# Transformer forward pass with Taylor, feed-forward, masked-attention and decay-attention phases

A Trainium2 kernel in raw Bass, and a series of changes to it. Each change is traced through the code, then its result is given.

The sync queue loads weight pieces of 1024 columns into five slots of `RAW`, and each piece is split into a rounded part `WH` and a remainder `WL`; `w_in`, `w_hi` and `w_ready` count the loads of each slot. TensorE projects activations into two alternating `pj` banks and two `ou` banks, with `pj_full`/`pj_done` and `ou_full`/`x_done` counting fills and releases. The phases taylor, ffn, l0x, l0f, l1a, l1x and l1f follow one another with layer norms between most of them. The helper `halves` runs the first steps of one half batch beside the last steps of the half before it. ScalarE, VectorE and Pool each run their own program, and only semaphore counts order them.

## The inputs

The reference program's inputs, by name, type and shape:

~~~text
x: float32 [8, 128, 512]
ctx_4096: float32 [8, 128, 512]
fside_Bx32xSxS2_0: float32 [8, 32, 128, 128]
mask_BxSxS2_bk0: bool [8, 128, 128]
L0_attn_up_w: float32 [128, 512]
L0_attn_gate_w: float32 [128, 512]
L0_attn_local_point: float32 [128]
L0_attn_local_approx_output: float32 [512, 128]
L0_attn_fuse_weight: float32 [512, 128, 6]
L0_attn_discount_factor: float32 [6]
L0_attn_ffn_gate_w: float32 [1248, 512]
L0_attn_ffn_up_w: float32 [1248, 512]
L0_attn_ffn_down_w: float32 [512, 1248]
L0_xattn_Wq: float32 [512, 4096]
L0_xattn_Wk: float32 [512, 4096]
L0_xattn_Wv: float32 [512, 4096]
L0_xattn_Wo: float32 [4096, 512]
L0_ffn_W_org: float32 [512, 512]
L0_ffn_lora_down: float32 [8, 512, 64]
L0_ffn_lora_up: float32 [8, 64, 512]
L0_ffn_lora_keys: float32 [8, 128]
L0_ffn_Wq: float32 [128, 512]
L1_attn_qkv_w: float32 [12288, 512]
L1_attn_out_w: float32 [512, 4096]
L1_attn_gate_w: float32 [4096, 512]
L1_attn_norm_w: float32 [4096]
L1_xattn_Wq: float32 [512, 512]
L1_xattn_Wk: float32 [512, 128]
L1_xattn_Wv: float32 [512, 128]
L1_xattn_Wo: float32 [512, 512]
L1_ffn_weight_q3: int8 [8192, 12]
L1_ffn_weight_norm: float32 [8192, 1]
L1_ffn_bias: float32 [512]
~~~

## The kernel

This version passes the check below. Parts that the changes do not touch are left out, as marked.

~~~python
import numpy as np
import concourse.bass as bass
from concourse import mybir
from contextlib import ExitStack
FP32 = mybir.dt.float32
F32R = mybir.dt.float32r
I32 = mybir.dt.int32
U8 = mybir.dt.uint8
ACT = mybir.ActivationFunctionType
ALU = mybir.AluOpType
AX = mybir.AxisListType
P = 128
B, S, D = 8, 128, 512
T = B * S
KC = D // P
HALF = T // 2
HB = B // 2
NSLOT, PIECE = 5, 1024
TAYLOR = 7
FG = 5
FPAD = FG * 256
HG = 16
E, R = 8, 64
KVH, GQ, HD = 8, 4, 16
EPS = 1e-5
MASKED = 1e30
PJ_PER = dict(ln=B, taylor=4, ffn=FG * 8, l0x=HG * 16, l0f=8, l1a=HG * 20, l1xv=4, l1x=4 * KC, l1f=4)
PJ_ORDER = ["ln0", "taylor", "ffn", "ln1", "l0x", "ln2", "l0f", "ln3", "l1a", "ln4", "l1xv", "l1x", "l1f", "ln5"]
OU_PER = dict(taylor=B, ffn=FG * B, l0x=HG * B, l0f=2 * B, l1a=HG * B, l1x=B, l1f=B)
OU_ORDER = ["taylor", "ffn", "l0x", "l0f", "l1a", "l1x", "l1f"]
CONSTS_IN = ["identity", "local_point", "discount", "bias", "lora_keys", "lora_wq", "expert_rows", "norm_w",
             "one", "block_mask", "q3", "q3_norm"]
FFN_STEPS = [("F", 0), ("F", 1), ("O", 0), ("F", 2), ("O", 1), ("F", 3), ("O", 2), ("O", 3)]
# ... lines 34 to 38 left out
def halves(engine, groups, half):
    last = groups - 1
    half((0, 0), None)
    with engine.Fori(0, last) as i:
        half((i, 1), (i, 0))
        half((i + 1, 0), (i, 1))
    half((last, 1), (last, 0))
    half(None, (last, 1))
# ... lines 47 to 57 left out
PJ = starts(PJ_ORDER, PJ_PER)
HI = starts(PJ_ORDER, {k: v if k in ("ln", "l1x", "l1f") else 2 if k == "l1xv" else 0 for k, v in PJ_PER.items()})
OU = starts(OU_ORDER, OU_PER)
SC = dict(l0x=0, l1a=HG * B, l1x=2 * HG * B)
PV = dict(l0x=0, l1a=HG * B, l1x=2 * HG * B)
TP = dict(l0x=0, l1x=HG * B)
SLOT = dict(
# ... lines 65 to 73 left out
def build(nc, a):
    ctx = ExitStack()
    with ctx:
        def sb(name, shape, dt=FP32):
            return ctx.enter_context(nc.sbuf_tensor(name, shape, dt))
        def psum(name):
            return ctx.enter_context(nc.psum_tensor(name, [P, 512], FP32))
        def sem(name):
            return ctx.enter_context(nc.semaphore(name))
        RAW = sb("raw", [P, NSLOT, PIECE])
        WH = sb("w_hi", [P, NSLOT, PIECE], F32R)
        WL = sb("w_lo", [P, NSLOT, PIECE], F32R)
        X = sb("x", [P, B, D])
        XTH = sb("xt_hi", [P, KC, T], F32R)
        XTL = sb("xt_lo", [P, KC, T], F32R)
        with ExitStack() as shared:
            Y = shared.enter_context(nc.sbuf_tensor("y", [P, B, D], FP32))
            SQ = shared.enter_context(nc.sbuf_tensor("sumsq", [P, B, 256], FP32))
            G = shared.enter_context(nc.sbuf_tensor("gate", [P, 2, 512], FP32))
            F = shared.enter_context(nc.sbuf_tensor("silu", [P, 2, 512], FP32))
        CH = sb("ctx_hi", [P, KC, T], F32R)
        CL = sb("ctx_lo", [P, KC, T], F32R)
        NA = 3840
        with ExitStack() as shared:
            QK = shared.enter_context(nc.sbuf_tensor("queries_keys", [P, 4, 512], FP32))
            VT = shared.enter_context(nc.sbuf_tensor("values", [P, HB, 256], FP32))
            TA = shared.enter_context(nc.sbuf_tensor("probs_turned", [P, 2, 256], FP32))
        AH = sb("act_hi", [P, NA], F32R)
        AL = sb("act_lo", [P, NA], F32R)
        with ExitStack() as shared:
            FS = shared.enter_context(nc.sbuf_tensor("side", [P, 2, HB, 2, S], FP32))
        KXH = sb("keys_hi", [P, 2, 512], F32R)
        KXL = sb("keys_lo", [P, 2, 512], F32R)
        with ExitStack() as shared:
            M = shared.enter_context(nc.sbuf_tensor("mask_bias", [P, B, S], FP32))
            MI = shared.enter_context(nc.sbuf_tensor("mask_int", [P, B, S // 4], I32))
            QI = shared.enter_context(nc.sbuf_tensor("q3_int", [P, 4, 64, 3], I32))
        VP = sb("values_padded", [P, 2, PIECE], F32R)
        PR = sb("probs", [P, 2, 512])
        DT = sb("decay", [P, 256])
        IDN = sb("identity", [P, P])
        BIAS = sb("bias", [P, D])
        Q3 = sb("q3_packed", [P, 4, 16 * 3], I32)
        QN = sb("q3_norm", [P, 4, 16])
        QT = sb("q3_tmp", [P, 4, 64], I32)
        QU = sb("q3_tmp2", [P, 4, 64], I32)
        QN2 = sb("q3_norm2", [P, 64])
        ST = sb("bn_stats", [P, B, 6])
        MV = sb("bn_mean_var", [P, B, 2])
        VE = sb("var_eps", [P, B])
        SD = sb("std", [P, B])
        RS = sb("rstd", [P, B])
        LP = sb("local_point", [P, 1])
        DC = sb("discount", [P, 6])
        CE = sb("coef_exp", [P, 6])
        MX = sb("row_max", [P, 4, 4])
        NM = sb("neg_max", [P, 4, 4])
        SU = sb("row_sum", [P, 4, 2])
        SM = sb("row_sum_min", [P, 2])
        RC = sb("row_recip", [P, 8])
        KEYS = sb("lora_keys", [P, E])
        LQ = sb("lora_wq", [P, KC, P])
        SEL = sb("expert_rows", [E, KC, P])
        XM = sb("x_sum", [P, KC, B])
        XM2 = sb("x_sum_lo", [P, KC, B])
        XM3 = sb("x_sum_all", [P, KC, B])
        LQT = sb("lora_q", [P, B])
        LS = sb("lora_exp", [B, E])
        LSM = sb("lora_stats", [B, 4])
        LCO = sb("lora_coef", [B, E])
        LCT = sb("lora_coef_t", [E, B])
        LCR = sb("lora_coef_rows", [P, KC, B])
        NW = sb("norm_w", [P, 2 * HG])
        ONE = sb("one", [P, 1])
        BM = sb("block_mask", [P, GQ])
        SS = sb("mean_sq", [P, B])
        SSD = sb("mean_sq_std", [P, B])
        YR = sb("y_scale", [P, B])
# ... lines 152 to 173 left out
            ("ce_ready", "ta_d", "ta_k", "ta_t", "ta_hi", "ta_lo"))
        ff_sg, ff_hi, ff_lo = (sem(n) for n in ("ff_sg", "ff_hi", "ff_lo"))
        m_ready, fm_ready = sem("m_ready"), [sem("fm_ready0"), sem("fm_ready1")]
        sx_nm, sx_exp, sx_sm, sx_rc, sx_pn = (sem(n) for n in ("sx_nm", "sx_exp", "sx_sm", "sx_rc", "sx_pn"))
        lf_sum, lf_pe, lf_v, lf_a, lf_hi, lf_lo = (sem(n) for n in
            ("lf_sum", "lf_pe", "lf_v", "lf_a", "lf_hi", "lf_lo"))
        y_zero, la_sg, la_gt, la_sqa, la_gfhi, la_gflo = (
            sem(n) for n in ("y_zero", "la_sg", "la_gt", "la_sqa", "la_gfhi", "la_gflo"))
        la_ss, la_v, la_a, la_y = sem("la_ss"), sem("la_v"), sem("la_a"), sem("la_y")
        pads_zero, pad_ready, on_done, lx_pn = (sem(n) for n in ("pads_zero", "pad_ready", "on_done", "lx_pn"))
        kr_full, kr_hi, kr_lo, kx_ready, lx_max, lx_nm, lx_exp, lx_rc, lx_on = (sem(n) for n in
            ("kr_full", "kr_hi", "kr_lo", "kx_ready", "lx_max", "lx_nm", "lx_exp", "lx_rc", "lx_on"))
        dq, w_deq, bias_added = sem("dq"), sem("w_deq"), sem("bias_added")
        def f32(ap):
            return ap.bitcast(FP32)
        def wslot(t, s, cols):
            return t[:, s, :].rearrange("p (c n) -> p c n", n=cols)
        def wpair(t, s, cols):
            return t[:, s:s + 2, :].rearrange("p s (c n) -> p (s c) n", n=cols)
        def heads_of(which, h, j):
            return QK[:, 2 * which + h, j * S:(j + 1) * S]
        def tile_b(t):
            return t[:, 3584:3840]
        def grp(t, m):
            return t[:, m * 512:(m + 1) * 512]
        def q1(t, c):
            return t[:, c * 256:(c + 1) * 256]
# ... lines 201 to 203 left out
        SUMS = SU[:, :, :].rearrange("p a b -> p (a b)")
        PADS = [(WH[:, 4, :], WL[:, 4, :]), (VP[:, 0, :], VP[:, 1, :])]
        FSF = FS[:, :, :, :, :].rearrange("p a b h s -> p (a b h s)")
        TY = [FSF[:, n * 512:(n + 1) * 512] for n in range(4)]
        MF = M[:, :, :].rearrange("p b s -> p (b s)")
        GT = [FSF[:, 0:256], FSF[:, 256:512]]
        SQT = [FSF[:, 512:768], FSF[:, 768:1024]]
        HF = [MF[:, 0:512], MF[:, 512:1024]]
        SG = PR[:, 0, :]
        def part(t, j):
            return t[:, j // 2, (j % 2) * 256:(j % 2 + 1) * 256]
        def score(j):
            return sc[j // 2][:, (j % 2) * 256:(j % 2 + 1) * 256]
        def turned_probs(j):
            return tp[:, (j % 2) * 256:(j % 2 + 1) * 256]
        def nth(base, i, per, j):
            return i * per + (base + j), (base + j) % 2
# ... lines 221 to 223 left out
        CONSTS = [IDN[:], LP[:], DC[:], BIAS[:], KEYS[:], LQ[:], SEL[:], NW[:], ONE[:], BM[:], Q3[:], QN[:]]
        @block.sync
        def _(sp):
            def load(s, k, src):
                if not isinstance(k, int) or k > 0:
                    sp.wait_ge(w_ready[s], k)
                sp.dma_start(RAW[:, s, :], src).then_inc(w_in[s], 16)
            def load_ctx(n, c):
                if n or c >= 2:
                    sp.wait_ge(c_ready, KC * n + max(c - 1, 0))
                sp.dma_start(FSF[:, (c % 2) * T:(c % 2 + 1) * T], a["ctx_t"][c]).then_inc(c_in[c % 2], 16)
            for n in range(2):
                sp.dma_start(X[:, n * HB:(n + 1) * HB, :],
                             a["x"][n * HB:(n + 1) * HB].rearrange("b p d -> p b d")).then_inc(x_in, 16)
            for dst, name in zip(CONSTS, CONSTS_IN):
                sp.dma_start(dst, a[name]).then_inc(consts_in, 16)
            for s in range(NSLOT):
                load(s, 0, a["taylor_w"][s])
            sp.dma_start(MI[:], a["mask"]).then_inc(mask_in, 16)
            for s in range(3):
                load(s, SLOT["ffn"][s], a["ffn_w"][0, s])
            sp.wait_ge(ta_lo, 2 * TAYLOR)
            load_ctx(0, 0)
            load_ctx(0, 1)
# ... lines 248 to 251 left out
            load_ctx(0, 3)
            sp.wait_ge(c_ready, KC)
            with sp.Fori(0, HG) as i:
                for s in range(4):
                    load(s, i + SLOT["l0x"][s], a["l0x_w"][bass.ds(i, 1), s].rearrange("a p n -> (a p) n"))
                for hf in range(2):
                    sp.wait_ge(sx_nm, i * B + (hf + 1) * HB)
                    sp.dma_start(FS[:, hf].rearrange("p b h s -> p (b h s)"),
                                 a["side"][bass.ds(i, 1), hf].rearrange("a p n -> (a p) n")).then_inc(fs_in[hf], 16)
# ... lines 261 to 263 left out
            with sp.Fori(0, HG) as i:
                for s in range(NSLOT):
                    load(s, i + SLOT["l1a"][s], a["l1a_w"][bass.ds(i, 1), s].rearrange("a p n -> (a p) n"))
                sp.wait_ge(sc_done, i * B + 2 + SC["l1a"])
                sp.dma_start(DT[:], a["decay"][bass.ds(i, 1)].rearrange("a p n -> (a p) n")).then_inc(dt_in, 16)
            for s in range(NSLOT):
                load(s, SLOT["l1x"][s], a["l1x_w"][s])
            sp.wait_ge(la_gflo, HG * B)
            sp.wait_ge(la_sqa, HG * B + 2)
            for c in range(KC):
                load_ctx(1, c)
            for s in range(2):
                load(2 + s, SLOT["l1x_o"][s], a["l1x_w"][NSLOT + s])
            for b in range(B):
                sp.wait_ge(x_done, OU["l1f"] + b + 1)
                sp.dma_start(a["out"][b], X[:, b, :]).then_inc(out_done, 16)
            sp.wait_ge(out_done, 16 * B)
        @block.gpsimd
        def _(pool):
            def hold(*waits):
                for s, v in waits:
                    pool.wait_ge(s, v)
                pool.sem_inc(passed, 1)
            def split_lo(s, k):
                pool.wait_ge(w_hi[s], k + 1)
                pool.tensor_tensor(WL[:, s, :], RAW[:, s, :], f32(WH[:, s, :]), ALU.subtract).then_inc(w_ready[s], 1)
            def split(s, k, free=None):
                pool.wait_ge(w_in[s], k * 16 + 16)
                hold(*([free] if free else []))
                pool.tensor_tensor(WH[:, s, :], RAW[:, s, :], ONE[:].broadcast_to((P, PIECE)), ALU.mult).then_inc(w_hi[s], 1)
                pool.wait_ge(w_hi[s], k + 1)
                pool.tensor_tensor(WL[:, s, :], RAW[:, s, :], f32(WH[:, s, :]), ALU.subtract).then_inc(w_ready[s], 1)
            def split_ctx(n):
                for c in range(KC):
                    src = FSF[:, (c % 2) * T:(c % 2 + 1) * T]
                    pool.wait_ge(c_in[c % 2], 16 * (2 * n + c // 2 + 1))
                    pool.tensor_tensor(CH[:, c, :], src, ONE[:].broadcast_to((P, T)), ALU.mult).then_inc(c_hi, 1)
                    pool.wait_ge(c_hi, KC * n + c + 1)
                    pool.tensor_tensor(CL[:, c, :], src, f32(CH[:, c, :]), ALU.subtract).then_inc(c_ready, 1)
            pool.wait_ge(consts_in, 16 * len(CONSTS))
            for s in range(NSLOT):
# ... lines 305 to 307 left out
            with pool.Fori(1, FG) as i:
                split(0, i + SLOT["ffn"][0], (pj_full, i * 8 + (PJ["ffn"] - 1)))
                split(1, i + SLOT["ffn"][1], (pj_full, i * 8 + PJ["ffn"]))
                split(2, i + SLOT["ffn"][2], (ou_full, i * B + OU["ffn"]))
            split_ctx(0)
            pool.wait_ge(m_ready, 1)
            def add_masks(i):
                for hf in range(2):
                    pool.wait_ge(fs_in[hf], i * 16 + 16)
                    for h in range(2):
                        pool.tensor_tensor(FS[:, hf, :, h, :], FS[:, hf, :, h, :], M[:, hf * HB:(hf + 1) * HB, :],
                                           ALU.add).then_inc(fm_ready[hf], 1)
            for s, ahead in enumerate((6, 4, 0)):
                split(s, SLOT["l0x"][s], (pj_full, PJ["l0x"] - ahead))
            add_masks(0)
            split(3, SLOT["l0x"][3], (ou_full, OU["l0x"]))
            with pool.Fori(1, HG) as i:
                for s in range(3):
                    split_lo(s, i + SLOT["l0x"][s])
                add_masks(i)
                split_lo(3, i + SLOT["l0x"][3])
            for s in range(4):
                split_lo(s, SLOT["l0f"][s])
            split(4, SLOT["l0f"][4], (ou_full, OU["taylor"] + B))
            split(0, SLOT["l0f_up"], (ou_full, OU["l0f"] + B))
            pool.memset(Y[:], 0.0).then_inc(y_zero, 1)
            pool.memset(SQ[:], 0.0).then_inc(y_zero, 1)
            pool.wait_ge(ou_full, OU["l0f"] + 2 * B)
            for s, ahead in enumerate((8, 6, 0, 4)):
                split(s, SLOT["l1a"][s], (pj_full, PJ["l1a"] - ahead))
            split(4, SLOT["l1a"][4], (ou_full, OU["l1a"]))
            with pool.Fori(1, HG) as i:
                for s in (0, 1, 3, 2, 4):
                    split_lo(s, i + SLOT["l1a"][s])
            for s in (0, 1, 3, 2, 4):
                split_lo(s, SLOT["l1x"][s])
            pool.wait_ge(la_y, B)
            split_ctx(1)
            pool.wait_ge(pj_full, PJ["l1xv"] + 4)
            for pads in PADS:
                pool.wait_ge(w_deq, 1)
                for t in pads:
# ... lines 350 to 353 left out
            def pair(i, first, last):
                def pad_values(bb):
                    hold((pv_full, i * 16 + (PV["l1x"] + 8 * bb - 8)))
                    for t, pad in zip((AH, AL), PADS[bb % 2]):
                        src = f32(t[:, bass.ds(i * 256 + (V1 + bb * P), P)]).rearrange("p (k w) -> p k w", w=HD)
                        pool.tensor_tensor(pad.rearrange("p (k w) -> p k w", w=P)[:, :, 0:HD], src,
                                           ONE[:].unsqueeze(2).broadcast_to((P, KVH, HD)), ALU.mult).then_inc(pad_ready, 1)
                def block_keys(n, part):
                    t, kx = ((CH, KXH), (CL, KXL))[part]
# ... lines 363 to 365 left out
                    pool.tensor_tensor(kx[:, n % 2, :].rearrange("p (j s) -> p j s", j=GQ),
                                       keys.unsqueeze(1).broadcast_to((P, GQ, S)),
                                       BM[:].unsqueeze(2).broadcast_to((P, GQ, S)), ALU.mult).then_inc(kx_ready, 1)
                if first:
                    for n in range(2):
# ... lines 371 to 373 left out
                for m in range(16):
                    hold((lx_rc, i * 16 + (m + 1)))
                    p = PR[:, m % 2, :].rearrange("p (h s) -> p h s", h=GQ)
                    pool.tensor_tensor(p, p, RC[:, m % 2 * GQ:(m % 2 + 1) * GQ].unsqueeze(2).broadcast_to((P, GQ, S)),
                                       ALU.mult).then_inc(lx_pn, 1)
                    if not (last and m >= 12):
                        block_keys(m // 2 + 2, m % 2)
# ... lines 381 to 386 left out
        def _(pe):
# ... lines 388 to 392 left out
            def pj_free(n):
                if not isinstance(n, int) or n >= 2:
                    pe.wait_ge(pj_done, n - 1)
            def ou_free(n):
                if not isinstance(n, int) or n >= 2:
                    pe.wait_ge(x_done, n - 1)
            def layer_norm(l):
                for b in range(B):
                    n = PJ[f"ln{l}"] + b
                    pe.wait_ge(ln_x, B * l + b + 1)
                    pj_free(n)
                    for c in range(KC):
                        last = pe.transpose(pj[n % 2][:, c * P:(c + 1) * P], PR[:, b % 2, c * P:(c + 1) * P], IDN[:])
                    last.then_inc(pj_full, 1)
# ... lines 407 to 412 left out
            def both(ts, f):
                return tuple(f(t) for t in ts)
            XT, C, W, A = (XTH, XTL), (CH, CL), (WH, WL), (AH, AL)
            def wide(x, hf):
                return lambda c: both(x, lambda t: t[:, c, hf * HALF:(hf + 1) * HALF])
            def rows(x, b):
                return lambda c: both(x, lambda t: t[:, c, b * S:(b + 1) * S])
            def wcols(s, j, cols=256, width=P):
                return lambda c: both(W, lambda t: wslot(t, s, cols)[:, c, j * width:(j + 1) * width])
            def wrows(s):
                return lambda c: both(W, lambda t: wpair(t, s, 512)[:, c, :])
            def ready(s, k):
                pe.wait_ge(w_ready[s], k + 1)
# ... lines 426 to 562 left out
            def l1a_half(now, before):
                for kind, n in L1A_STEPS:
                    if kind in "FS" and now:
                        i, hf = now
                    elif kind in "VO" and before:
                        i, hf = before
                        t = i * B + (hf * HB + n)
                    else:
                        continue
                    if kind == "F" and n < 6:
                        s = (0, 1, 3)[n // 2]
                        if hf == 0 and n % 2 == 0:
                            ready(s, i + SLOT["l1a"][s])
                        project(nth(PJ["l1a"], i, 20, hf * 10 + n), wcols(s, n % 2), wide(XT, hf))
                    elif kind == "F":
                        if hf == 0 and n == 6:
                            ready(2, i + SLOT["l1a"][2])
                        project(nth(PJ["l1a"], i, 20, hf * 10 + n), rows(XT, hf * HB + n - 6), wcols(2, 0, 256, 256), 256)
                    elif kind == "S":
                        pe.wait_ge(pj_done, i * 20 + (PJ["l1a"] + hf * 10 + 4))
                        pe.wait_ge(sc_done, i * B + (SC["l1a"] + hf * HB + 2))
                        for j in range(HB):
                            for h in range(2):
                                last = pe.matmul(score(j)[:, h * S:(h + 1) * S], heads_of(1, h, j), heads_of(0, h, j),
                                                 start=True, stop=True)
                            last.then_inc(sc_full, 1)
                    elif kind == "V":
                        if n == 0:
                            pe.wait_ge(pj_done, i * 20 + (PJ["l1a"] + hf * 10 + 10))
                        pe.wait_ge(sc_done, t + (SC["l1a"] + 3))
                        pe.wait_ge(pv_done, t + (PV["l1a"] + 1))
                        for h in range(2):
                            last = pe.matmul(pv[:, h * S:(h + 1) * S], VT[:, n, h * S:(h + 1) * S],
                                             part(PR, n)[:, h * S:(h + 1) * S], start=True, stop=True)
                        last.then_inc(pv_full, 1)
                    else:
                        m, bank = nth(OU["l1a"], i, B, hf * HB + n)
                        if hf == 0 and n == 0:
                            ready(4, i + SLOT["l1a"][4])
                        pe.wait_ge(la_gflo, t + 1)
                        ou_free(m)
                        for h in range(2):
                            last = mm3(ou[bank][:], both(A, lambda t: tile_b(t)[:, h * S:(h + 1) * S]),
                                       wcols(4, 0, 512, 512)(h), h == 0, h == 1)
                        last.then_inc(ou_full, 1)
# ... lines 608 to 639 left out
            def pair(i, first, last):
# ... lines 641 to 686 left out
                for m in range(16):
# ... lines 688 to 694 left out
                    if m == 11:
                        if first:
                            pe.wait_ge(w_ready[3], SLOT["l1x_o"][1] + 1)
                        output(0)
                    if m >= 9 and m % 2 and not last:
# ... lines 700 to 705 left out
            for c in range(KC):
                n, bank = nth(PJ["l1f"], 0, 0, c)
                pj_free(n)
                for o in range(KC):
                    last = pe.transpose(pj[bank][:, o * P:(o + 1) * P], RAW[:, 0:2, :].rearrange("p s (o i) -> p (s o) i", i=512)[:, o, c * P:(c + 1) * P], IDN[:])
                last.then_inc(pj_full, 1)
            layer_norm(5)
            for b in range(B):
# ... lines 714 to 716 left out
                for c in range(KC):
                    last = mm3(ou[bank][:], rows(XT, b)(c), wrows(0)(c), c == 0, c == KC - 1)
                last.then_inc(ou_full, 1)
        @block.scalar
        def _(act):
            def hi(fill, dst, src, scale=1.0):
                act.wait_ge(pj_full, fill[0] + 1)
                act.activation(dst, src, ACT.Copy, scale=scale).then_inc(pj_hi, 1)
            def layer_norm(l):
                act.wait_ge(ln_var, l + 1)
                act.activation(SD[:], VE[:], ACT.Sqrt).then_inc(ln_std, 1)
                for b in range(B):
                    n, bank = nth(PJ[f"ln{l}"], 0, 0, b)
                    hi((n, bank), XTH[:, :, b * S:(b + 1) * S], pj[bank][:].rearrange("p (c s) -> p c s", c=KC))
            def weight_hi(s, k):
                act.wait_ge(w_in[s], k * 16 + 16)
                act.wait_ge(w_hi[s], k)
                act.activation(WH[:, s, :], RAW[:, s, :], ACT.Copy).then_inc(w_hi[s], 1)
            act.sem_inc(lx_exp, 2)
            act.wait_ge(consts_in, 16 * len(CONSTS))
            act.activation(CE[:], DC[:], ACT.Exp, scale=-1.0).then_inc(ce_ready, 1)
            layer_norm(0)
            for hf in range(2):
                for m in range(TAYLOR):
                    if hf:
                        act.wait_ge(*((ta_used, m + 1) if m < TAYLOR - 1 else (ou_full, OU["taylor"] + HB)))
                    act.wait_ge(ta_t, hf * TAYLOR + m + 1)
                    act.activation(grp(AH, m), TY[3 * (m % 2)], ACT.Copy,
                                   scale=CE[:, m - 1:m] if m else 1.0).then_inc(ta_hi, 1)
            def ffn_half(now, before):
                for kind, f in FFN_STEPS:
                    if kind == "F" and now:
# ... lines 749 to 751 left out
                        if f % 2 == 0:
                            act.wait_ge(pj_full, n + 1)
                            act.wait_ge(pj_done, n)
                            act.activation(SG, pj[bank][:], ACT.Sigmoid).then_inc(ff_sg, 1)
                        else:
                            act.wait_ge(pj_done, n + 1)
                            if j == 0:
                                act.wait_ge(ou_full, i * B + (OU["ffn"] + hf * HB - HB))
                            act.activation(grp(AH, 2 * hf + j), HF[j], ACT.Copy).then_inc(ff_hi, 1)
            halves(act, FG, ffn_half)
            layer_norm(1)
            act.wait_ge(pj_done, PJ["l0x"])
            def l0x_half(now, before):
                for kind, n in L0X_STEPS:
                    if kind in "FS" and now:
                        i, hf = now
                    elif kind in "TVO" and before:
                        i, hf = before
                        t = i * B + (hf * HB + n)
                    else:
                        continue
                    def exps(j):
                        act.wait_ge(sx_nm, i * B + (hf * HB + j + 9))
                        for h in range(2):
                            p = part(PR, j)[:, h * S:(h + 1) * S]
                            last = act.activation(p, p, ACT.Exp, bias=NM[:, j, h:h + 1], accum_out=SU[:, j, h:h + 1])
                        last.then_inc(sx_exp, 1)
                    if kind == "F":
                        fill = nth(PJ["l0x"], i, 16, hf * 8 + n)
                        bank = pj[fill[1]]
                        act.wait_ge(pj_full, fill[0] + 1)
                        if n < 4:
                            act.activation(QK[:, n, :], bank[:], ACT.Copy, scale=S ** -0.5 if n < 2 else 1.0).then_inc(pj_done, 1)
                        else:
                            act.activation(VT[:, n - 4, :], bank[:, 0:256], ACT.Copy).then_inc(pj_done, 1)
                        if n in (6, 7):
                            exps(n - 4)
                        if hf and n in (1, 3, 7):
                            weight_hi(n // 2 if n < 4 else 2, i + (SLOT["l0x"][n // 2 if n < 4 else 2] + 1))
                    elif kind == "O":
                        if hf and n == 3:
                            act.wait_ge(ou_full, t + (OU["l0x"] + 1))
                            weight_hi(3, i + (SLOT["l0x"][3] + 1))
                    elif kind == "S":
                        exps(0)
                        exps(1)
                    elif kind == "T":
                        act.wait_ge(tp_full, t + 1)
                        act.activation(TA[:, n % 2, :], turned_probs(n), ACT.Copy).then_inc(tp_done, 1)
                    else:
                        act.wait_ge(pv_full, t + 1)
                        act.wait_ge(ou_full, t + OU["l0x"])
                        act.activation(tile_b(AH), pv[:, 0:256], ACT.Copy).then_inc(ct_hi, 1)
            halves(act, HG, l0x_half)
            layer_norm(2)
# ... lines 807 to 809 left out
            for hf in range(2):
                if hf:
                    act.wait_ge(ou_full, OU["l0f"] + B + HB)
                for e in range(KC):
                    n, bank = nth(PJ["l0f"], 0, 0, hf * 4 + e)
                    act.wait_ge(pj_done, n + 1)
                    act.activation(grp(AH, e), TY[bank], ACT.Copy).then_inc(lf_hi, 1)
            layer_norm(3)
            act.wait_ge(y_zero, 2)
            act.wait_ge(pv_done, PV["l1a"] + 1)
            def l1a_half(now, before):
                for kind, n in L1A_STEPS:
                    if kind in "FS" and now:
                        i, hf = now
                    elif kind in "VO" and before:
                        i, hf = before
                        t = i * B + (hf * HB + n)
                    else:
                        continue
                    if kind == "O":
                        if hf and n == 3:
                            act.wait_ge(ou_full, t + (OU["l1a"] + 1))
                            weight_hi(4, i + (SLOT["l1a"][4] + 1))
                    elif kind == "F":
                        m, bank = nth(PJ["l1a"], i, 20, hf * 10 + n)
                        act.wait_ge(pj_full, m + 1)
                        if n in (4, 5):
                            if not isinstance(i, int) or i or hf:
                                act.wait_ge(la_gt, i * B + hf * HB)
                            act.activation(G[:, n - 4, :], pj[bank][:], ACT.Sigmoid).then_inc(la_sg, 1)
                        else:
                            x = n if n < 4 else n - 2
                            w = 512 if n < 4 else 256
                            act.activation(F[:, x % 2, 0:w], pj[bank][:, 0:w], ACT.Sigmoid).then_inc(la_sg, 1)
                        if hf and n in (1, 3, 5, 9):
                            slot = {1: 0, 3: 1, 5: 3, 9: 2}[n]
                            weight_hi(slot, i + (SLOT["l1a"][slot] + 1))
                    elif kind == "V":
                        bank = n % 2
                        act.wait_ge(la_gt, t + 1)
                        act.wait_ge(ou_full, t + OU["l1a"])
                        act.activation(tile_b(AH), GT[bank], ACT.Copy).then_inc(la_gfhi, 1)
                        act.wait_ge(la_sqa, t + 1)
                        act.activation(SQT[bank], pv[:, 0:256], ACT.Square).then_inc(pv_done, 1)
            halves(act, HG, l1a_half)
            act.wait_ge(la_v, 1)
            act.activation(SSD[:], SS[:], ACT.Sqrt).then_inc(la_a, 1)
            layer_norm(4)
            for hf in range(2):
                if hf:
# ... lines 860 to 863 left out
                for m, bank in enumerate(key_banks[hf]):
                    act.activation(CH[:, m, hf * HALF:(hf + 1) * HALF], bank[:], ACT.Copy).then_inc(kr_hi, 1)
            for s in range(2, 4):
                act.wait_ge(w_in[s], (SLOT["l1x_o"][s - 2] + 1) * 16)
                act.activation(WH[:, s, :], RAW[:, s, :], ACT.Copy).then_inc(w_hi[s], 1)
            def pair(i, first, last):
                def queries(f):
                    fill = nth(PJ["l1x"], i, KC, f)
                    hi(fill, q1(AH, f % KC), pj[fill[1]][:, 0:256])
                def exps(m):
                    n, bank = nth(0, i, 16, m)
                    act.wait_ge(lx_nm, n + 1)
                    for h in range(GQ):
                        at = bank * GQ + h
                        done = act.activation(PR[:, bank, h * S:(h + 1) * S], sc[bank][:, h * S:(h + 1) * S], ACT.Exp,
                                              bias=NM[:, bank, h:h + 1], scale=HD ** -0.5,
                                              accum_out=SUMS[:, at:at + 1])
                    done.then_inc(lx_exp, 1)
                def heads(bb):
                    act.wait_ge(pv_full, i * 16 + (PV["l1x"] + 8 * bb + 8))
                    act.wait_ge(ou_full, i * 2 + (OU["l1x"] + bb))
                    act.activation(AH[:, ON1:ON1 + 512], (pv, ou[1])[bb % 2][:], ACT.Copy).then_inc(lx_on, 1)
                if first:
                    for c in range(KC):
# ... lines 888 to 912 left out
        def _(dve):
# ... lines 914 to 919 left out
            def add_output(n, bank, dst):
                dve.wait_ge(ou_full, n + 1)
                dve.tensor_tensor(dst, dst, ou[bank][:], ALU.add).then_inc(x_done, 1)
            def add_output_b(n, bank, b):
                add_output(n, bank, X[:, b, :])
# ... lines 925 to 928 left out
            def layer_norm(l):
                if l == 4:
                    dve.wait_ge(la_y, B)
                elif l:
                    dve.wait_ge(x_done, OU[{1: "l0x", 2: "l0f", 3: "l1a", 5: "l1f"}[l]])
                if l in (0, 4):
                    for b in range(B):
                        dve.bn_stats(ST[:, b, :], X[:, b, :]).then_inc(ln_stat, 1)
                dve.wait_ge(ln_stat, B * (l + 1))
                for b in range(B):
                    last = dve.bn_aggr(MV[:, b, :], ST[:, b, :])
                last.then_inc(ln_aggr, 1)
                dve.wait_ge(ln_aggr, l + 1)
                dve.tensor_scalar(VE[:], MV[:, :, 1], EPS, None, ALU.add).then_inc(ln_var, 1)
                dve.wait_ge(ln_std, l + 1)
                dve.reciprocal(RS[:], SD[:]).then_inc(ln_rstd, 1)
                dve.wait_ge(ln_rstd, l + 1)
                def turned(b):
                    n, bank = nth(PJ[f"ln{l}"], 0, 0, b)
                    at = (slice(None), slice(None), slice(b * S, (b + 1) * S))
                    lo((n, bank), HI[f"ln{l}"] + b, XTL[at], pj[bank][:].rearrange("p (c s) -> p c s", c=KC), XTH[at])
                for b in range(B):
                    if b >= 2:
                        dve.wait_ge(pj_full, PJ[f"ln{l}"] + b - 1)
                    dve.tensor_scalar(PR[:, b % 2, :], X[:, b, :], MV[:, b, 0:1], RS[:, b:b + 1],
                                      ALU.subtract, ALU.mult).then_inc(ln_x, 1)
                    if b >= 2:
                        turned(b - 2)
                turned(B - 2)
                turned(B - 1)
            def dequantise():
# ... lines 960 to 964 left out
                SHR, SHL, AND, OR = ALU.logical_shift_right, ALU.logical_shift_left, ALU.bitwise_and, ALU.bitwise_or
# ... lines 966 to 1145 left out
            for hf in range(2):
                for e in range(KC):
                    n, bank = nth(PJ["l0f"], 0, 0, hf * 4 + e)
                    dve.wait_ge(pj_full, n + 1)
                    dve.tensor_tensor(TY[bank].rearrange("p (b s) -> p b s", b=HB),
                                      pj[bank][:].rearrange("p (b s) -> p b s", b=HB),
                                      LCR[:, e, hf * HB:(hf + 1) * HB].unsqueeze(2).broadcast_to((P, HB, S)),
                                      ALU.mult).then_inc(pj_done, 1)
                    dve.wait_ge(lf_hi, hf * 4 + e + 1)
                    dve.tensor_tensor(grp(AL, e), TY[bank], f32(grp(AH, e)), ALU.subtract).then_inc(lf_lo, 1)
                for b in range(HB):
                    n, bank = nth(OU["l0f"], 0, 0, B + hf * HB + b)
                    add_last(n, bank, hf * HB + b)
            layer_norm(3)
            dve.wait_ge(y_zero, 2)
            def l1a_half(now, before):
                def decayed(i, hf, j):
                    t = i * B + (hf * HB + j)
                    if hf == 0 and j == 0:
                        dve.wait_ge(dt_in, i * 16 + 16)
                    dve.wait_ge(sc_full, i * B + (SC["l1a"] + hf * HB + 2 * (j // 2) + 2))
                    dve.tensor_tensor(part(PR, j), score(j), DT[:], ALU.mult).then_inc(sc_done, 1)
                for kind, n in L1A_STEPS:
                    if kind in "FS" and now:
                        i, hf = now
                    elif kind in "VO" and before:
                        i, hf = before
                        t = i * B + (hf * HB + n)
                    else:
                        continue
                    if kind == "F":
                        m, bank = nth(PJ["l1a"], i, 20, hf * 10 + n)
                        dve.wait_ge(la_sg, m + (1 - PJ["l1a"]))
                        if n in (4, 5):
                            g = G[:, n - 4, :]
                            dve.tensor_scalar(g, g, NW[:, bass.ds(i * 2 + (n - 4), 1)], None, ALU.mult).then_inc(pj_done, 1)
                        else:
                            x = n if n < 4 else n - 2
                            dst = QK[:, n, :] if n < 4 else VT[:, n - 6, :]
                            w = dst.shape[1]
                            dve.tensor_tensor(dst, F[:, x % 2, 0:w], pj[bank][:, 0:w], ALU.mult).then_inc(pj_done, 1)
                        if n in (6, 7):
                            decayed(i, hf, n - 4)
                    elif kind == "S":
                        decayed(i, hf, 0)
                        decayed(i, hf, 1)
                    elif kind == "V":
                        bank, b = n % 2, hf * HB + n
                        dve.wait_ge(pv_full, t + (PV["l1a"] + 1))
                        dve.tensor_tensor(GT[bank].rearrange("p (h s) -> p h s", h=2),
                                          pv[:, 0:256].rearrange("p (h s) -> p h s", h=2),
                                          G[:, :, n * S:(n + 1) * S], ALU.mult).then_inc(la_gt, 1)
                        dve.wait_ge(la_gfhi, t + 1)
                        dve.tensor_tensor(tile_b(AL), GT[bank], f32(tile_b(AH)), ALU.subtract).then_inc(la_gflo, 1)
                        dve.wait_ge(pv_done, t + (PV["l1a"] + 2))
                        dve.tensor_tensor(SQ[:, b, :], SQ[:, b, :], SQT[bank], ALU.add).then_inc(la_sqa, 1)
                    else:
                        m, bank = nth(OU["l1a"], i, B, hf * HB + n)
                        add_output(m, bank, Y[:, hf * HB + n, :])
            halves(dve, HG, l1a_half)
            dve.wait_ge(la_ss, 1)
            dve.tensor_scalar(SS[:], tp[:, 0:B], 1.0 / (2 * HG * P), EPS, ALU.mult, ALU.add).then_inc(la_v, 1)
            dve.wait_ge(la_a, 1)
            dve.reciprocal(YR[:], SSD[:]).then_inc(la_v, 1)
            dve.wait_ge(la_v, 2)
            for b in range(B):
                dve.scalar_tensor_tensor(X[:, b, :], Y[:, b, :], YR[:, b:b + 1], X[:, b, :],
                                         ALU.mult, ALU.add).then_inc(la_y, 1)
            layer_norm(4)
            for hf in range(2):
                n, bank = nth(PJ["l1xv"], 0, 0, hf)
                dve.wait_ge(pj_full, n + 1)
                dve.tensor_copy(TY[hf], pj[bank][:]).then_inc(pj_done, 1)
            dequantise()
            for hf in range(2):
# ... lines 1221 to 1226 left out
                for m, bank in enumerate(key_banks[hf]):
                    dve.wait_ge(kr_hi, hf * KC + m + 1)
                    dve.tensor_tensor(CL[:, m, at], bank[:], f32(CH[:, m, at]), ALU.subtract).then_inc(kr_lo, 1)
            for s in range(2, 4):
                dve.wait_ge(w_hi[s], SLOT["l1x_o"][s - 2] + 1)
                dve.tensor_tensor(WL[:, s, :], RAW[:, s, :], f32(WH[:, s, :]), ALU.subtract).then_inc(w_ready[s], 1)
            def pair(i, first, last):
                def queries(f):
                    fill = nth(PJ["l1x"], i, KC, f)
                    lo(fill, i * KC + (HI["l1x"] + f), q1(AL, f % KC), pj[fill[1]][:, 0:256], q1(AH, f % KC))
                def row_max(m):
# ... lines 1238 to 1241 left out
                    dve.wait_ge(lx_max, i * 16 + (m + 1))
                    dve.tensor_scalar(NM[:, bank, :], MX[:, bank, :], -HD ** -0.5, None, ALU.mult).then_inc(lx_nm, 1)
                def row_recip(m):
                    dve.wait_ge(lx_exp, i * 16 + (m + 3))
# ... lines 1246 to 1299 left out
def arr(a):
    return np.ascontiguousarray(a)
def blocks(w):
    return w.reshape(-1, P, w.shape[-1]).transpose(1, 0, 2)
def kernel(**inputs):
# ... lines 1305 to 1316 left out
    def in_cols(w):
        return w.reshape(-1, 256, KC, P).transpose(0, 3, 2, 1).reshape(-1, P, PIECE)
    def out_rows(w):
        return w.reshape(-1, 2, P, 512).transpose(0, 2, 1, 3).reshape(-1, P, PIECE)
    def square(w):
        return blocks(w).reshape(P, 2, PIECE).transpose(1, 0, 2)
# ... lines 1323 to 1358 left out
    for name, v in arrays.items():
        v = arr(v)
        sent["in_" + name] = v
        aps[name] = nc.dram_tensor("in_" + name, v.shape, mybir.dt.from_np(v.dtype), kind="ExternalInput").ap()
    aps["out"] = nc.dram_tensor("out_x", (B, S, D), FP32, kind="ExternalOutput").ap()
# ... lines 1364 to 1367 left out
~~~

## The check

Each version is built for the chip and then run in the instruction-level simulator with its race detector on. The run must end, and the outputs must be finite and agree with the reference within bounds. A version can fail by a data race (a PSUM bank conflict among them), a semaphore race, a deadlock, NaN or inf, wrong values, a read of memory that it has not written, or a refusal by the build. The simulator fills memory that was never written with NaN and refuses most reads of bytes that still belong to an earlier tile.

## Change 1, to the kernel above

~~~diff
--- before.py
+++ after.py
@@ -284,9 +284,6 @@
                 for s, v in waits:
                     pool.wait_ge(s, v)
                 pool.sem_inc(passed, 1)
-            def split_lo(s, k):
-                pool.wait_ge(w_hi[s], k + 1)
-                pool.tensor_tensor(WL[:, s, :], RAW[:, s, :], f32(WH[:, s, :]), ALU.subtract).then_inc(w_ready[s], 1)
             def split(s, k, free=None):
                 pool.wait_ge(w_in[s], k * 16 + 16)
                 hold(*([free] if free else []))
@@ -311,36 +308,31 @@
                 split(2, i + SLOT["ffn"][2], (ou_full, i * B + OU["ffn"]))
             split_ctx(0)
             pool.wait_ge(m_ready, 1)
-            def add_masks(i):
+            with pool.Fori(0, HG) as i:
+                for s, ahead in enumerate((6, 4, 0)):
+                    split(s, i + SLOT["l0x"][s], (pj_full, i * 16 + (PJ["l0x"] - ahead)))
                 for hf in range(2):
                     pool.wait_ge(fs_in[hf], i * 16 + 16)
                     for h in range(2):
                         pool.tensor_tensor(FS[:, hf, :, h, :], FS[:, hf, :, h, :], M[:, hf * HB:(hf + 1) * HB, :],
                                            ALU.add).then_inc(fm_ready[hf], 1)
-            for s, ahead in enumerate((6, 4, 0)):
-                split(s, SLOT["l0x"][s], (pj_full, PJ["l0x"] - ahead))
-            add_masks(0)
-            split(3, SLOT["l0x"][3], (ou_full, OU["l0x"]))
-            with pool.Fori(1, HG) as i:
-                for s in range(3):
-                    split_lo(s, i + SLOT["l0x"][s])
-                add_masks(i)
-                split_lo(3, i + SLOT["l0x"][3])
-            for s in range(4):
-                split_lo(s, SLOT["l0f"][s])
+                split(3, i + SLOT["l0x"][3], (ou_full, i * B + OU["l0x"]))
+            split(0, SLOT["l0f"][0], (pj_full, PJ["l0x"] + HG * 16 - 6))
+            split(1, SLOT["l0f"][1], (pj_full, PJ["l0x"] + HG * 16 - 4))
+            split(2, SLOT["l0f"][2], (pj_full, PJ["l0x"] + HG * 16))
+            split(3, SLOT["l0f"][3], (ou_full, OU["l0x"] + HG * B))
             split(4, SLOT["l0f"][4], (ou_full, OU["taylor"] + B))
             split(0, SLOT["l0f_up"], (ou_full, OU["l0f"] + B))
             pool.memset(Y[:], 0.0).then_inc(y_zero, 1)
             pool.memset(SQ[:], 0.0).then_inc(y_zero, 1)
             pool.wait_ge(ou_full, OU["l0f"] + 2 * B)
+            with pool.Fori(0, HG) as i:
+                for s, ahead in enumerate((8, 6, 0, 4)):
+                    split(s, i + SLOT["l1a"][s], (pj_full, i * 20 + (PJ["l1a"] - ahead)))
+                split(4, i + SLOT["l1a"][4], (ou_full, i * B + OU["l1a"]))
             for s, ahead in enumerate((8, 6, 0, 4)):
-                split(s, SLOT["l1a"][s], (pj_full, PJ["l1a"] - ahead))
-            split(4, SLOT["l1a"][4], (ou_full, OU["l1a"]))
-            with pool.Fori(1, HG) as i:
-                for s in (0, 1, 3, 2, 4):
-                    split_lo(s, i + SLOT["l1a"][s])
-            for s in (0, 1, 3, 2, 4):
-                split_lo(s, SLOT["l1x"][s])
+                split(s, SLOT["l1x"][s], (pj_full, PJ["l1a"] + HG * 20 - ahead))
+            split(4, SLOT["l1x"][4], (ou_full, OU["l1a"] + HG * B))
             pool.wait_ge(la_y, B)
             split_ctx(1)
             pool.wait_ge(pj_full, PJ["l1xv"] + 4)
@@ -728,10 +720,6 @@
                 for b in range(B):
                     n, bank = nth(PJ[f"ln{l}"], 0, 0, b)
                     hi((n, bank), XTH[:, :, b * S:(b + 1) * S], pj[bank][:].rearrange("p (c s) -> p c s", c=KC))
-            def weight_hi(s, k):
-                act.wait_ge(w_in[s], k * 16 + 16)
-                act.wait_ge(w_hi[s], k)
-                act.activation(WH[:, s, :], RAW[:, s, :], ACT.Copy).then_inc(w_hi[s], 1)
             act.sem_inc(lx_exp, 2)
             act.wait_ge(consts_in, 16 * len(CONSTS))
             act.activation(CE[:], DC[:], ACT.Exp, scale=-1.0).then_inc(ce_ready, 1)
@@ -765,7 +753,7 @@
                 for kind, n in L0X_STEPS:
                     if kind in "FS" and now:
                         i, hf = now
-                    elif kind in "TVO" and before:
+                    elif kind in "TV" and before:
                         i, hf = before
                         t = i * B + (hf * HB + n)
                     else:
@@ -786,12 +774,6 @@
                             act.activation(VT[:, n - 4, :], bank[:, 0:256], ACT.Copy).then_inc(pj_done, 1)
                         if n in (6, 7):
                             exps(n - 4)
-                        if hf and n in (1, 3, 7):
-                            weight_hi(n // 2 if n < 4 else 2, i + (SLOT["l0x"][n // 2 if n < 4 else 2] + 1))
-                    elif kind == "O":
-                        if hf and n == 3:
-                            act.wait_ge(ou_full, t + (OU["l0x"] + 1))
-                            weight_hi(3, i + (SLOT["l0x"][3] + 1))
                     elif kind == "S":
                         exps(0)
                         exps(1)
@@ -821,16 +803,12 @@
                 for kind, n in L1A_STEPS:
                     if kind in "FS" and now:
                         i, hf = now
-                    elif kind in "VO" and before:
+                    elif kind == "V" and before:
                         i, hf = before
                         t = i * B + (hf * HB + n)
                     else:
                         continue
-                    if kind == "O":
-                        if hf and n == 3:
-                            act.wait_ge(ou_full, t + (OU["l1a"] + 1))
-                            weight_hi(4, i + (SLOT["l1a"][4] + 1))
-                    elif kind == "F":
+                    if kind == "F":
                         m, bank = nth(PJ["l1a"], i, 20, hf * 10 + n)
                         act.wait_ge(pj_full, m + 1)
                         if n in (4, 5):
@@ -841,9 +819,6 @@
                             x = n if n < 4 else n - 2
                             w = 512 if n < 4 else 256
                             act.activation(F[:, x % 2, 0:w], pj[bank][:, 0:w], ACT.Sigmoid).then_inc(la_sg, 1)
-                        if hf and n in (1, 3, 5, 9):
-                            slot = {1: 0, 3: 1, 5: 3, 9: 2}[n]
-                            weight_hi(slot, i + (SLOT["l1a"][slot] + 1))
                     elif kind == "V":
                         bank = n % 2
                         act.wait_ge(la_gt, t + 1)
~~~

The change removes the ScalarE function `weight_hi` and Pool's `split_lo`, so that Pool's `split` writes both `WH` and `WL` through the l0x, l0f, l1a and l1x weight loads. Two things are to be checked: whether each `pj_full` or `ou_full` count given to `split` covers the last matmul that reads the old slot, and whether every `w_hi[s]` count waited for has exactly one producer.

In l1a each half makes ten fills. `s = (0, 1, 3)[n // 2]` puts fills 0–1 on slot 0, 2–3 on slot 1 and 4–5 on slot 3; fills 6–9 read slot 2. The second half reads last, so slots 0 to 3 are free at `PJ["l1a"]` + 20i + 12, 14, 20 and 16. The next `split` asks for 20(i + 1) less 8, 6, 0 and 4, the same counts, and slot 4 waits for all eight outputs. In l0x the removed `weight_hi` calls followed fills 9, 11, 15 and the eighth output; 16 less 6, 4, 0 and `i * B` repeat those points. The l0f and l1x calls use trip 16. The Trainium skill's PSUM page states that matmuls complete in program order, so earlier reads are covered.

Formerly a slot had one `split` and sixteen `weight_hi` per phase; now it has seventeen `split` calls. Each raises `w_hi[s]` once, just before its own `pool.wait_ge(w_hi[s], k + 1)`. In the printed lines ScalarE now adds only for the later `l1x_o` loads, which VectorE awaits. Every new `split` waits on matmuls of an earlier trip or phase, so no circle forms.

Verdict: it passes the check.

Result: the version passed the check.

## Change 2, on top of change 1

~~~diff
--- before.py
+++ after.py
@@ -177,8 +177,8 @@
         sx_nm, sx_exp, sx_sm, sx_rc, sx_pn = (sem(n) for n in ("sx_nm", "sx_exp", "sx_sm", "sx_rc", "sx_pn"))
         lf_sum, lf_pe, lf_v, lf_a, lf_hi, lf_lo = (sem(n) for n in
             ("lf_sum", "lf_pe", "lf_v", "lf_a", "lf_hi", "lf_lo"))
-        y_zero, la_sg, la_gt, la_sqa, la_gfhi, la_gflo = (
-            sem(n) for n in ("y_zero", "la_sg", "la_gt", "la_sqa", "la_gfhi", "la_gflo"))
+        y_zero, la_sg, la_sq, la_sqa, la_gfhi, la_gflo = (
+            sem(n) for n in ("y_zero", "la_sg", "la_sq", "la_sqa", "la_gfhi", "la_gflo"))
         la_ss, la_v, la_a, la_y = sem("la_ss"), sem("la_v"), sem("la_a"), sem("la_y")
         pads_zero, pad_ready, on_done, lx_pn = (sem(n) for n in ("pads_zero", "pad_ready", "on_done", "lx_pn"))
         kr_full, kr_hi, kr_lo, kx_ready, lx_max, lx_nm, lx_exp, lx_rc, lx_on = (sem(n) for n in
@@ -269,7 +269,6 @@
             for s in range(NSLOT):
                 load(s, SLOT["l1x"][s], a["l1x_w"][s])
             sp.wait_ge(la_gflo, HG * B)
-            sp.wait_ge(la_sqa, HG * B + 2)
             for c in range(KC):
                 load_ctx(1, c)
             for s in range(2):
@@ -721,6 +720,7 @@
                     n, bank = nth(PJ[f"ln{l}"], 0, 0, b)
                     hi((n, bank), XTH[:, :, b * S:(b + 1) * S], pj[bank][:].rearrange("p (c s) -> p c s", c=KC))
             act.sem_inc(lx_exp, 2)
+            act.sem_inc(la_sq, 1)
             act.wait_ge(consts_in, 16 * len(CONSTS))
             act.activation(CE[:], DC[:], ACT.Exp, scale=-1.0).then_inc(ce_ready, 1)
             layer_norm(0)
@@ -812,8 +812,7 @@
                         m, bank = nth(PJ["l1a"], i, 20, hf * 10 + n)
                         act.wait_ge(pj_full, m + 1)
                         if n in (4, 5):
-                            if not isinstance(i, int) or i or hf:
-                                act.wait_ge(la_gt, i * B + hf * HB)
+                            act.wait_ge(pv_done, i * B + (PV["l1a"] + hf * HB + 1))
                             act.activation(G[:, n - 4, :], pj[bank][:], ACT.Sigmoid).then_inc(la_sg, 1)
                         else:
                             x = n if n < 4 else n - 2
@@ -821,11 +820,12 @@
                             act.activation(F[:, x % 2, 0:w], pj[bank][:, 0:w], ACT.Sigmoid).then_inc(la_sg, 1)
                     elif kind == "V":
                         bank = n % 2
-                        act.wait_ge(la_gt, t + 1)
+                        act.wait_ge(pv_full, t + (PV["l1a"] + 1))
+                        act.wait_ge(la_sqa, t + 1)
+                        act.activation(SQT[bank], pv[:, 0:256], ACT.Square).then_inc(la_sq, 1)
+                        act.wait_ge(pv_done, t + (PV["l1a"] + 2))
                         act.wait_ge(ou_full, t + OU["l1a"])
                         act.activation(tile_b(AH), GT[bank], ACT.Copy).then_inc(la_gfhi, 1)
-                        act.wait_ge(la_sqa, t + 1)
-                        act.activation(SQT[bank], pv[:, 0:256], ACT.Square).then_inc(pv_done, 1)
             halves(act, HG, l1a_half)
             act.wait_ge(la_v, 1)
             act.activation(SSD[:], SS[:], ACT.Sqrt).then_inc(la_a, 1)
@@ -1166,14 +1166,13 @@
                         decayed(i, hf, 1)
                     elif kind == "V":
                         bank, b = n % 2, hf * HB + n
-                        dve.wait_ge(pv_full, t + (PV["l1a"] + 1))
+                        dve.wait_ge(la_sq, t + 2)
                         dve.tensor_tensor(GT[bank].rearrange("p (h s) -> p h s", h=2),
                                           pv[:, 0:256].rearrange("p (h s) -> p h s", h=2),
-                                          G[:, :, n * S:(n + 1) * S], ALU.mult).then_inc(la_gt, 1)
+                                          G[:, :, n * S:(n + 1) * S], ALU.mult).then_inc(pv_done, 1)
+                        dve.tensor_tensor(SQ[:, b, :], SQ[:, b, :], SQT[bank], ALU.add).then_inc(la_sqa, 1)
                         dve.wait_ge(la_gfhi, t + 1)
                         dve.tensor_tensor(tile_b(AL), GT[bank], f32(tile_b(AH)), ALU.subtract).then_inc(la_gflo, 1)
-                        dve.wait_ge(pv_done, t + (PV["l1a"] + 2))
-                        dve.tensor_tensor(SQ[:, b, :], SQ[:, b, :], SQT[bank], ALU.add).then_inc(la_sqa, 1)
                     else:
                         m, bank = nth(OU["l1a"], i, B, hf * HB + n)
                         add_output(m, bank, Y[:, hf * HB + n, :])
~~~

The change squares `pv` on ScalarE before VectorE gates it, replaces `la_gt` with `la_sq`, moves the `pv_done` increment to VectorE and drops the sync queue's `la_sqa` wait. Two things are to be checked: whether `la_gflo` at `HG * B` implies that the last reads of `SQT` are over before `load_ctx`, and whether the `la_sq` and `pv_done` waits can all be met in order.

`load_ctx(1, 0)` fills `FSF[:, 0:1024]`, which holds both `GT` halves and both `SQT` halves. In VectorE's V step the add that reads `SQT[bank]` now stands before the subtract that raises `la_gflo`. The count `HG * B` = 128 comes from the subtract at t = 127, behind that step's add. The Trainium skill's TensorE page calls VectorE's queue strict FIFO, so the last `SQT` read is over. The subtract also awaited ScalarE's copy of `GT` through `la_gfhi`.

`act.sem_inc(la_sq, 1)` starts `la_sq` at 1, so square t makes it t + 2, VectorE's wait. That square needs `pv_full` for t and `la_sqa` at t + 1; the dropped wait for `HG * B + 2` shows a start of 2, so this is add t − 2. Gate t then raises `pv_done` to `t + (PV["l1a"] + 2)`, which ScalarE awaits only after squaring. PE's next `pv` write needs the same count, after both readers. The `G` wait counts the gates that `la_gt` counted at that step. Every wait points backwards.

Verdict: it passes the check.

Result: the version passed the check.

## Change 3, to the kernel above

~~~diff
--- before.py
+++ after.py
@@ -311,23 +311,19 @@
                 split(2, i + SLOT["ffn"][2], (ou_full, i * B + OU["ffn"]))
             split_ctx(0)
             pool.wait_ge(m_ready, 1)
-            def add_masks(i):
+            with pool.Fori(0, HG) as i:
+                for s, ahead in enumerate((6, 4, 0)):
+                    split(s, i + SLOT["l0x"][s], (pj_full, i * 16 + (PJ["l0x"] - ahead)))
                 for hf in range(2):
                     pool.wait_ge(fs_in[hf], i * 16 + 16)
                     for h in range(2):
                         pool.tensor_tensor(FS[:, hf, :, h, :], FS[:, hf, :, h, :], M[:, hf * HB:(hf + 1) * HB, :],
                                            ALU.add).then_inc(fm_ready[hf], 1)
-            for s, ahead in enumerate((6, 4, 0)):
-                split(s, SLOT["l0x"][s], (pj_full, PJ["l0x"] - ahead))
-            add_masks(0)
-            split(3, SLOT["l0x"][3], (ou_full, OU["l0x"]))
-            with pool.Fori(1, HG) as i:
-                for s in range(3):
-                    split_lo(s, i + SLOT["l0x"][s])
-                add_masks(i)
-                split_lo(3, i + SLOT["l0x"][3])
-            for s in range(4):
-                split_lo(s, SLOT["l0f"][s])
+                split(3, i + SLOT["l0x"][3], (ou_full, i * B + OU["l0x"]))
+            split(0, SLOT["l0f"][0], (pj_full, PJ["l0x"] + HG * 16 - 6))
+            split(1, SLOT["l0f"][1], (pj_full, PJ["l0x"] + HG * 16 - 4))
+            split(2, SLOT["l0f"][2], (pj_full, PJ["l0x"] + HG * 16))
+            split(3, SLOT["l0f"][3], (ou_full, OU["l0x"] + HG * B))
             split(4, SLOT["l0f"][4], (ou_full, OU["taylor"] + B))
             split(0, SLOT["l0f_up"], (ou_full, OU["l0f"] + B))
             pool.memset(Y[:], 0.0).then_inc(y_zero, 1)
~~~

The change makes Pool call `split` for every l0x weight load and for the first four l0f loads, in place of `split_lo` there. Two things are to be checked: whether the `pj_full` and `ou_full` counts cover the last matmul reads of each `WH` slot, and whether each l0x and l0f load has a single writer of `WH` and a single increment of `w_hi[s]`.

In l0x ScalarE calls `weight_hi` for slots 0, 1 and 2 after waiting for fills 9, 11 and 15 of a trip's sixteen, so those slots are released at `PJ["l0x"]` + 16i + 10, 12 and 16. The new `split` for trip i + 1 asks for 16(i + 1) less 6, 4 and 0, the same counts. Slot 3 waits for all eight outputs, and the l0f calls use trip 16. The matmul reads are covered.

`weight_hi` is still called in ScalarE's `l0x_half`. At i = 0, hf = 1, n = 1 it takes k = `SLOT["l0x"][0]` + 1, waits for load k and for `w_hi[0]` at k, which Pool's trip 0 supplied, and writes `WH[:, 0, :]`. Pool's trip 1 calls `split(0, k, ...)`, waits for the same load and for `pj_full` at `PJ["l0x"]` + 10, which ScalarE has just passed, and writes the same piece.

Neither write awaits the other: a data race. Load k is also counted twice in `w_hi[0]`, but each increment follows its write. Pool's subtract raises `w_ready[0]`.

Verdict: it fails with a data race.

Result: the version failed with a data race.

~~~text
RaceCondition: Single-core race (core 0)
WRITE(w_hi) without proper synchronization with prior op WRITE(w_hi) which is Pool instruction #66, but this WRITE is only synchronized with Pool instructions through #61.
Prior Instruction I-396 :  PL TensorTensor out=[dt.float32r@w_hi_set:[[5120, 128], [1, 1024]]] in=[dt.float32@raw_set:[[5120, 128], [1, 1024]], dt.float32@one_set:[[1, 128], [0, 1024]]] op=AluOpType.mult  update:S[w_hi0]++1
Current Instruction I-5548 : ACT Activation wait:S[w_hi0]>=R[Activation_tmp_5540] out=[dt.float32r@w_hi_set:[[5120, 128], [1, 1024]]] in=[dt.float32@raw_set:[[5120, 128], [1, 1024]], 0, 1, 0] func=ActivationFunctionType.Copy  update:S[w_hi0]++1
~~~

## Change 4, on top of change 2

~~~diff
--- before.py
+++ after.py
@@ -269,6 +269,7 @@
             for s in range(NSLOT):
                 load(s, SLOT["l1x"][s], a["l1x_w"][s])
             sp.wait_ge(la_gflo, HG * B)
+            sp.wait_ge(la_sqa, HG * B + 2)
             for c in range(KC):
                 load_ctx(1, c)
             for s in range(2):
@@ -798,7 +799,6 @@
                     act.activation(grp(AH, e), TY[bank], ACT.Copy).then_inc(lf_hi, 1)
             layer_norm(3)
             act.wait_ge(y_zero, 2)
-            act.wait_ge(pv_done, PV["l1a"] + 1)
             def l1a_half(now, before):
                 for kind, n in L1A_STEPS:
                     if kind in "FS" and now:
~~~

The change adds a sync-queue wait on `la_sqa` before `load_ctx(1, c)` and removes ScalarE's wait on `pv_done` before the l1a halves. Two things are to be checked: whether `la_sqa` reaches `HG * B + 2` by the end of l1a, and whether ScalarE's remaining waits order its first l1a accesses to `G`, `SQT` and `pv` after the earlier phase's uses.

VectorE's V step adds `SQT[bank]` into `SQ` and raises `la_sqa` once per t, and l1a has 16 trips of 8, so 128 adds. The kernel above carries the same wait for `HG * B + 2` = 130 over the same 128 adds, so the count starts at 2. The last add precedes the subtract that brings `la_gflo` to 128, already awaited on the line before. The l1x loads are issued earlier on the sync queue, so nothing in l1a waits for what follows.

ScalarE's first write of `G` is at n = 4 of half (0, 0), behind `act.wait_ge(pv_done, i * B + (PV["l1a"] + hf * HB + 1))`. With i = hf = 0 that is `PV["l1a"] + 1` = 129, the removed count. Its first read of `pv` and write of `SQT` follow `pv_full` at 129, which PE raises only after its own `pv_done` wait for 129. `SQT` was `TY[1]` in l0f; `layer_norm(3)` waits for `ln_var`, which VectorE raises after its l0f subtracts. `y_zero` still guards the shared buffers. All first accesses stay ordered.

Verdict: it passes the check.

Result: the version passed the check.

## Change 5, on top of change 2

~~~diff
--- before.py
+++ after.py
@@ -720,7 +720,6 @@
                     n, bank = nth(PJ[f"ln{l}"], 0, 0, b)
                     hi((n, bank), XTH[:, :, b * S:(b + 1) * S], pj[bank][:].rearrange("p (c s) -> p c s", c=KC))
             act.sem_inc(lx_exp, 2)
-            act.sem_inc(la_sq, 1)
             act.wait_ge(consts_in, 16 * len(CONSTS))
             act.activation(CE[:], DC[:], ACT.Exp, scale=-1.0).then_inc(ce_ready, 1)
             layer_norm(0)
@@ -798,7 +797,6 @@
                     act.activation(grp(AH, e), TY[bank], ACT.Copy).then_inc(lf_hi, 1)
             layer_norm(3)
             act.wait_ge(y_zero, 2)
-            act.wait_ge(pv_done, PV["l1a"] + 1)
             def l1a_half(now, before):
                 for kind, n in L1A_STEPS:
                     if kind in "FS" and now:
~~~

The change removes ScalarE's initial `sem_inc` of `la_sq` and its wait on `pv_done` before the l1a halves. Two things are to be checked: whether ScalarE's first l1a accesses to `G`, `SQT` and `pv` stay ordered after the earlier phase's uses, and whether `la_sq` can reach the `t + 2` that VectorE awaits before ScalarE itself waits for `pv_done`.

ScalarE's first `G` write, at n = 4 of half (0, 0), waits for `pv_done` at `PV["l1a"] + 1` = 129, the count of the removed wait. Its first `pv` read and `SQT` write follow `pv_full` at 129, and PE raises that only after its own `pv_done` wait for 129. `layer_norm(3)` still puts ScalarE behind VectorE's l0f work on the bytes of `SQT`. These accesses stay ordered.

With the `sem_inc` gone, `la_sq` starts at 0, and the only line that raises it is ScalarE's square. At t = 0 that square makes it 1. ScalarE then waits for `pv_done` at `t + (PV["l1a"] + 2)` = 130.

`pv_done` stands at 129, and in l1a only VectorE's gate raises it. That gate is behind `dve.wait_ge(la_sq, t + 2)`, which needs 2. The second increment is ScalarE's square at t = 1, behind the wait for 130. VectorE waits for ScalarE and ScalarE for VectorE. `la_gflo` stays 0, so PE's first O step waits for 1, Pool stops behind PE, and the sync queue waits for VectorE's `sc_done`: a deadlock.

Verdict: it deadlocks.

Result: the version deadlocked.

~~~text
DeadlockException: Deadlock detected!
simulate(): machine quiescent with 7 timeline(s) still parked — deadlock:
  Core 0: DVE waits for ACT, ACT waits for DVE.
  The program has branches, so an instruction said to be still to come may never run.
  Core 0: DVE is stuck at I-7752 (TensorTensor, kernel.py:1168): la_sq (Sem173) is 1 and must be >= 2. ACT I-5913 (Activation, kernel.py:823) adds 1 on each pass of its loop, and ACT is stuck in that loop at I-5918; 15 more instructions would add to it.
  Core 0: ACT is stuck at I-5918 (RegisterAlu, just before kernel.py:826): pv_done (Sem147) is 129 and must be >= 130. DVE I-7752 (TensorTensor, kernel.py:1168) would add 1, but DVE is stuck at it; 15 more instructions would add to it.
[cut]
~~~

## Change 6, to the kernel above

~~~diff
--- before.py
+++ after.py
@@ -821,7 +821,7 @@
                 for kind, n in L1A_STEPS:
                     if kind in "FS" and now:
                         i, hf = now
-                    elif kind in "VO" and before:
+                    elif kind == "V" and before:
                         i, hf = before
                         t = i * B + (hf * HB + n)
                     else:
~~~

The change makes ScalarE's `l1a_half` act on only the "V" steps of the `before` half, where it acted on "V" and "O" steps. Two things are to be checked: whether `w_hi[4]` still reaches every count that Pool's `split_lo(4, ...)` waits for, and whether the remaining `ou_full` waits still order ScalarE's writes of `tile_b(AH)` after the matmuls that read it.

ScalarE's `weight_hi(4, i + (SLOT["l1a"][4] + 1))` stands in the branch `if kind == "O":`. An O step now reaches `continue`, so the call is never made. Let k be `SLOT["l1a"][4]`. Pool's `split(4, SLOT["l1a"][4], ...)` brings `w_hi[4]` to k + 1. In trip 1 of its l1a loop, `split_lo(4, 1 + k)` waits for k + 2. ScalarE's other raises of `w_hi` in the printed code are for slots 0 to 3, so nothing raises `w_hi[4]` further.

Pool stops there and `w_ready[4]` stays at k + 1. PE, at the O step n = 0 of half (1, 0), waits in `ready(4, 1 + k)` for k + 2. `OU["l1a"]` is 8 + 40 + 128 + 16 = 192, so `ou_full` stays at 200 and VectorE's `add_output` waits for 201. ScalarE stops in its V step at t = 9, which needs `la_gt` at 10 and `ou_full` at 201, and the sync queue's next slot 4 load lacks `w_ready[4]`.

The V step keeps `act.wait_ge(ou_full, t + OU["l1a"])`, which covers output t − 1, the last reader of `tile_b(AH)`. That order holds, but all the engines deadlock on slot 4.

Verdict: it deadlocks.

Result: the version deadlocked.

~~~text
DeadlockException: Deadlock detected!
simulate(): machine quiescent with 8 timeline(s) still parked — deadlock:
  The program has branches, so an instruction said to be still to come may never run.
  Core 0: PL is stuck at I-512 (TensorTensor, kernel.py:289): w_hi4 (Sem117) is 3 and must be >= 4. Everything found on this core that adds to it has run; PL I-487 (TensorTensor, kernel.py:293) is the last in program order.
  Core 0: SP is stuck at I-8892 (FusedRegOps, just before kernel.py:230): w_ready4 (Sem122) is 3 and must be >= 4. PL I-512 (TensorTensor, kernel.py:289) would add 1, but PL is stuck at it; 1 more instruction would add to it.
[cut]
~~~

## Change 7, to the kernel above

~~~diff
--- before.py
+++ after.py
@@ -333,14 +333,13 @@
             pool.memset(Y[:], 0.0).then_inc(y_zero, 1)
             pool.memset(SQ[:], 0.0).then_inc(y_zero, 1)
             pool.wait_ge(ou_full, OU["l0f"] + 2 * B)
+            with pool.Fori(0, HG) as i:
+                for s, ahead in enumerate((8, 6, 0, 4)):
+                    split(s, i + SLOT["l1a"][s], (pj_full, i * 20 + (PJ["l1a"] - ahead)))
+                split(4, i + SLOT["l1a"][4], (ou_full, i * B + OU["l1a"]))
             for s, ahead in enumerate((8, 6, 0, 4)):
-                split(s, SLOT["l1a"][s], (pj_full, PJ["l1a"] - ahead))
-            split(4, SLOT["l1a"][4], (ou_full, OU["l1a"]))
-            with pool.Fori(1, HG) as i:
-                for s in (0, 1, 3, 2, 4):
-                    split_lo(s, i + SLOT["l1a"][s])
-            for s in (0, 1, 3, 2, 4):
-                split_lo(s, SLOT["l1x"][s])
+                split(s, SLOT["l1x"][s], (pj_full, PJ["l1a"] + HG * 20 - ahead))
+            split(4, SLOT["l1x"][4], (ou_full, OU["l1a"] + HG * B))
             pool.wait_ge(la_y, B)
             split_ctx(1)
             pool.wait_ge(pj_full, PJ["l1xv"] + 4)
~~~

The change makes Pool call `split` for every l1a weight load and for the five l1x loads that follow, in place of `split_lo` there. Two things are to be checked: whether each of these loads has one writer of `WH` and one increment of `w_hi[s]`, and whether the `pj_full` and `ou_full` counts cover the last matmul reads of each slot.

`weight_hi` is still called in ScalarE's `l1a_half`. At i = 0, hf = 1, n = 1 it follows the wait for fill 11, which is `pj_full` at `PJ["l1a"]` + 12. It takes k = `SLOT["l1a"][0]` + 1, waits for load k in `w_in[0]` and for `w_hi[0]` at k, supplied by Pool's trip 0, and writes `WH[:, 0, :]`.

Pool's trip 1 calls `split(0, k, ...)`. It waits for the same load and for `pj_full` at 20 + `PJ["l1a"]` − 8, again + 12, and writes the same piece. One fill releases both engines, and neither awaits the other's write, so this is a data race on slot 0. Both also raise `w_hi[0]`, counting load k twice, but each increment comes after its write. Pool's subtract then raises `w_ready[0]`.

The counts themselves hold: the second half last reads slots 0 to 3 at fills 11, 13, 19 and 15, so at counts 12, 14, 20 and 16, which are 20 less 8, 6, 0 and 4, and slot 4 waits for eight outputs. They order matmuls against a writer, not two writers.

Verdict: it fails with a data race.

Result: the version failed with a data race.

~~~text
RaceCondition: Single-core race (core 0)
WRITE(w_hi) without proper synchronization with prior op WRITE(w_hi) which is Pool instruction #206, but this WRITE is only synchronized with Pool instructions through #203.
Prior Instruction I-478 :  PL TensorTensor out=[dt.float32r@w_hi_set:[[5120, 128], [1, 1024]]] in=[dt.float32@raw_set:[[5120, 128], [1, 1024]], dt.float32@one_set:[[1, 128], [0, 1024]]] op=AluOpType.mult  update:S[w_hi0]++1
Current Instruction I-5944 : ACT Activation wait:S[w_hi0]>=R[Activation_tmp_5936] out=[dt.float32r@w_hi_set:[[5120, 128], [1, 1024]]] in=[dt.float32@raw_set:[[5120, 128], [1, 1024]], 0, 1, 0] func=ActivationFunctionType.Copy  update:S[w_hi0]++1
~~~
